# A change to a kernel

A Trainium2 kernel in raw Bass. Each change is traced through the code before it is run; then its result is given, and at the end why.

## The inputs

From the reference program:

~~~python
kernel_name = 'mk_adaln_attn_ffn_d1_seqx_r4_6fad38'
~~~

The reference program's inputs, by name, type and shape:

~~~text
x: float32 [64, 64, 512]
itok_B_0_7: int32 [64]
fside_8xS_0: float32 [8, 64]
itok_B_0_6: int32 [64]
L0_cond_weights: float32 [8, 64, 64]
L0_attn_WA: float32 [512, 256]
L0_attn_bA: float32 [256]
L0_attn_WB: float32 [256, 64]
L0_attn_bB: float32 [64]
L0_attn_WC: float32 [256, 1024]
L0_attn_bC: float32 [1024]
L0_attn_WUQ: float32 [128, 2048]
L0_attn_WUK: float32 [128, 2048]
L0_attn_WUV: float32 [128, 2048]
L0_attn_WZ: float32 [2048, 512]
L0_attn_bZ: float32 [512]
L0_cond2_W: float32 [512, 512]
L0_cond2_A: float32 [8, 16, 512]
L0_cond2_Bm: float32 [8, 512, 16]
L0_cond2_scalings: float32 [8]
L0_ffn_Wg: float32 [512, 4]
L0_ffn_bg: float32 [4]
L0_ffn_W1: float32 [4, 512, 2048]
L0_ffn_W2: float32 [4, 2048, 512]
~~~

## The kernel

This version passes the check below. Parts that the changes do not touch are left out, as marked.

~~~python
from contextlib import ExitStack
import numpy as np
import concourse.bass as bass
from concourse import mybir
F32 = mybir.dt.float32
F32R = mybir.dt.float32r
BF16 = mybir.dt.bfloat16
I32 = mybir.dt.int32
U32 = mybir.dt.uint32
ALU = mybir.AluOpType
ACT = mybir.ActivationFunctionType
AX = mybir.AxisListType.X
# ... lines 13 to 18 stand in the diff
TC = T // P
GB = 8
NG = B // GB
GT = GB * C
NPAIR = GT // P
NU = NH // 2
NTOK = B * C
NT = NTOK // P
NE, HID = 4, 2048
CAP = NTOK // NE
NCH = CAP // P
HC = HID // P
BITS = 3
# ... lines 32 to 39 stand in the diff
def const_columns():
    def rope(feature, size):
        theta = np.exp(-(feature // 2).astype(np.float32) / np.float32(size)
                       * np.log(np.float32(10000.0))).astype(np.float32)
        angle = (np.arange(1, C + 1, dtype=np.float32)[None] * theta[:, None]).astype(np.float32)
        sign = np.where(feature % 2 == 0, -1.0, 1.0).astype(np.float32)[:, None]
        return np.cos(angle), np.sin(angle) * sign
    p = np.arange(P)
    pairs = [rope(u * P + p, DR * NH) for u in range(NU)]
# ... lines 49 to 55 stand in the diff
        "before": p[:, None] < p[None], "iota": np.broadcast_to(p[None], (P, P)), "adapter": p[:, None] // RANK,
        "tile": np.broadcast_to(np.arange(NT)[None], (P, NT)),
        "fold": p[:, None] % NE == np.arange(NE)[None],
        "trial": np.broadcast_to(trial.view(np.float32), (P, CANDS * TRIALS)),
    }
def const_table(name):
    columns = const_columns()
    return np.concatenate([columns[n] for n in TABLES[name]], 1).astype(np.float32)
# ... lines 64 to 70 left out
def spread_weights(nc, K, dve, g, batches):
    for j in batches:
        h, n = j % 2, j // 2
        rows = slice(h * C, (h + 1) * C)
        s = dve.value_load(K["subj"][0:1, bass.ds(g * GB + j, 1)], min_val=0, max_val=NSUB - 1)
        nc.vector.tensor_copy(K["wblk"][rows, n, rows], K["wsub"][rows, bass.ds(s, 1), :].squeeze(1)
                              ).then_inc(K.sems["wblk_ready"], 1)
def absorb_weights(nc, K, A, W):
    HG = NH // 4
    with ExitStack() as ctx:
        def sb(name, shape, dt=F32):
            return ctx.enter_context(nc.sbuf_tensor(name, shape, dt))
        def bank(name):
            return ctx.enter_context(nc.psum_tensor(name, [P, 512], F32))
        def sem(name):
            return ctx.enter_context(nc.semaphore(name))
        up = {n: sb(f"up_{n}", [P, NH * DH]) for n in "qkv"}
        wz_own = sb("wz_raw", [P, 2, NPAIR, T])
        wz = (K["stage"], K["x_res"], wz_own[:, 0, :, :], wz_own[:, 1, :, :])
# ... lines 90 to 95 stand in the diff
        bank_m = [bank(f"w_m{i}") for i in range(4)]
        consts_in = sem("consts_in")
        up_in = {n: sem(f"up{n}_in") for n in "qkv"}
        up_more = [sem(f"up_in{i}") for i in range(1, HG)]
        wz_in = [sem(f"wz_in{i}") for i in range(HG)]
        small_in, wa_in, wc_in = sem("small_in"), sem("wa_in"), sem("wc_in")
# ... lines 102 to 105 left out
        s_hi, s_lo = sem("w_s_hi"), sem("w_s_lo")
        sum_mm = sem("w_sum_mm")
        zeroed = sem("w_zeroed")
        block = ctx.enter_context(nc.Block())
        wz_d = A["WZ"].rearrange("(h d) n -> d h n", d=DH)
        @block.sync
        def _(sp):
            sp.dma_start(K["always"][:, :], A["always"]).then_inc(consts_in, 16)
# ... lines 114 to 124 left out
                if i == 1:
                    sp.dma_start(wc[:, :, :], A["WC"].rearrange("(c p) n -> p c n", p=P)).then_inc(wc_in, 16)
            x_first = A["x"].rearrange("(g n j) c t -> g (j c) n t", n=NPAIR, j=2)[0]
            sp.wait_ge(m_mm, 4)
            sp.dma_start(K["stage"][:, :, :], x_first).then_inc(K.sems["x_in"], 16)
# ... lines 130 to 152 stand in the diff
                    if i >= 2:
                        act.wait_ge(a_mm if n == "q" else m_mm, i - 1 if n == "q" else 4 * (i - 1))
                    nc.scalar.copy(upT[n][:, i % 2, :], bank_t[n][:, :]).then_inc(t_ev[n], 1)
            transposed(0)
            for i in range(HG):
                if i + 1 < HG:
                    transposed(i + 1)
                act.wait_ge(a_mm, i + 1)
                nc.scalar.copy(W["Ah"][:, 512 * i:512 * i + 512], bank_a[:, :]).then_inc(a_hi, 1)
                for j in range(4):
                    act.wait_ge(m_mm, 4 * i + j + 1)
                    nc.scalar.copy(W["Mh"][:, 4 * i + j, :], bank_m[j][:, :]).then_inc(m_hi, 1)
                if i == 1:
                    act.wait_ge(wa_in, 16)
                    nc.scalar.copy(W["WAh"][:, :, :], wa[:, :, :]).then_inc(s_hi, 1)
                    act.wait_ge(wc_in, 16)
                    nc.scalar.copy(W["WCh"][:, :, :], wc[:, :, :]).then_inc(s_hi, 1)
# ... lines 170 to 177 stand in the diff
                                    ALU.subtract).then_inc(s_lo, 1)
            pool.wait_ge(s_hi, 2)
            nc.gpsimd.tensor_tensor(W["WCl"][:, :, :], wc[:, :, :], W["WCh"][:, :, :].bitcast(F32),
                                    ALU.subtract).then_inc(s_lo, 1)
            pool.wait_ge(s_hi, 3)
# ... lines 183 to 188 stand in the diff
                dve.wait_ge(t_mm["k"], i + 1)
                if i >= 2:
                    dve.wait_ge(a_mm, i - 1)
                nc.vector.tensor_copy(upT["k"][:, i % 2, :], bank_t["k"][:, :]).then_inc(t_ev["k"], 1)
            transposed(0)
            for i in range(HG):
# ... lines 195 to 197 left out
                nc.vector.tensor_tensor(W["Al"][:, 512 * i:512 * i + 512], bank_a[:, :],
                                        W["Ah"][:, 512 * i:512 * i + 512].bitcast(F32),
                                        ALU.subtract).then_inc(a_lo, 1)
                for j in range(4):
                    h = 4 * i + j
                    dve.wait_ge(m_hi, h + 1)
                    nc.vector.tensor_tensor(W["Ml"][:, h, :], bank_m[j][:, :], W["Mh"][:, h, :].bitcast(F32),
# ... lines 205 to 213 stand in the diff
        @block.tensor
        def _(pe):
            def transposes(i):
                for n in "qkv":
                    if i >= 1:
# ... lines 219 to 222 left out
                    for j in range(4):
                        h = 4 * i + j
                        last = nc.tensor.transpose(bank_t[n][:, j * P:(j + 1) * P], up[n][:, h * P:(h + 1) * P],
                                                   K.parts["ident"])
                    last.then_inc(t_mm[n], 1)
            pe.wait_ge(consts_in, 16)
            transposes(0)
            for i in range(HG):
# ... lines 231 to 243 left out
                pe.wait_ge(wz_in[i], 16)
                for j in range(4):
                    if i >= 1:
                        pe.wait_ge(m_lo, 4 * (i - 1) + j + 1)
                    nc.tensor.matmul(bank_m[j][:, :], upT["v"][:, s, j * P:(j + 1) * P], wz[i][:, j, :],
                                     start=True, stop=True).then_inc(m_mm, 1)
            pe.wait_ge(wa_in, 16)
            pe.wait_ge(t_ev["k"], HG)
            for i in range(2):
                for c in range(TC):
                    last = nc.tensor.matmul(bank_t["k"][:, 2 * i:2 * i + 2], wa[:, c, i * L:(i + 1) * L],
                                            K.parts["ones"][:, 0:2], start=c == 0, stop=c == TC - 1)
            last.then_inc(sum_mm, 1)
def lora_tiles(K):
    return (K["wblk"][:, :, :].rearrange("p n d -> p (n d)"),
            K["wsub"][:, :, :].rearrange("p n d -> p (n d)").rearrange("p (c n r) -> p c n r", c=TC, n=NADAPT))
HB = NH // 2
UB = NU // 2
STEPS = 2 * NPAIR
def attention(nc, K, A, W, out):
    with ExitStack() as ctx:
        def sb(name, shape, dt=F32):
            return ctx.enter_context(nc.sbuf_tensor(name, shape, dt))
        def bank(name):
            return ctx.enter_context(nc.psum_tensor(name, [P, 512], F32))
        def sem(name):
            return ctx.enter_context(nc.semaphore(name))
# ... lines 271 to 273 left out
        region = nc.sbuf_base
        kabs = sb("k_absorbed", [P, HB, GT])
        half_region = TC * GT * 4
        cond_h = nc.alloc_sbuf_tensor_at("cond_h", [P, TC, GT], F32R, offset=region)
        cond_l = nc.alloc_sbuf_tensor_at("cond_l", [P, TC, GT], F32R, offset=region + half_region)
        q32 = sb("q32", [P, GT])
        lat_h, lat_l = sb("lat_h", [P, 2, GT], F32R), sb("lat_l", [P, 2, GT], F32R)
        kv_tok = sb("kv_tok", [P, GB, L])
# ... lines 282 to 288 stand in the diff
        probT = sb("probT", [P, UB, P])
        mix_h = sb("mix_h", [P, 2, 2, UB, P], F32R)
        mix_l = sb("mix_l", [P, 2, 2, UB, P], F32R)
        kv32 = sb("kv32", [P, GT + C])
        assert nc.sbuf_base <= SMALL_AT
        lat32 = (kv32[:, 0:GT], q32[:, :])
        bank_p = [bank("bank_p0"), bank("bank_p1")]
        bank_s = ctx.enter_context(nc.psum_tensor("bank_s", [P, 2, 512], F32))
# ... lines 297 to 302 left out
        S.update((n, K.sems[n]) for n in ("x_in", "wblk_ready"))
        xres_in = K.xres_in
        x2_out = K.x2_out
        block = ctx.enter_context(nc.Block())
        x_d = A["x"].rearrange("(g n j) c t -> g (j c) n t", n=NPAIR, j=2)
        out_d = out.rearrange("(g n j) c t -> g (j c) n t", n=NPAIR, j=2)
        NR = NU + 1
# ... lines 310 to 343 left out
                    sp.wait_ge(x2_out[1], g * 32 + 32)
                    sp.dma_start(x_res[:, NPAIR - 1, :], x_d[g + 1, :, NPAIR - 1, :]).then_inc(xres_in[NPAIR - 1], 16)
            over_groups(sp, first, body)
        @block.gpsimd
        def _(pool):
# ... lines 349 to 356 stand in the diff
                nc.gpsimd.tensor_tensor(k_rope[:, :].rearrange("p (b t) -> p b t", b=GB),
                                        raw[:, 0, :].rearrange("p (b t) -> p b t", b=GB),
                                        K.parts["cosk"].unsqueeze(1).to_broadcast([P, GB, C]),
                                        ALU.mult).then_inc(S["cos_ev"], 1)
            def q_cos(g, u):
                pool.wait_ge(S["raw_ev"], g * NR + u + 2)
                cos = K.parts["cosq"][:, u * C:(u + 1) * C]
                nc.gpsimd.tensor_tensor(q_rope[:, u % UB, :].rearrange("p (b t) -> p b t", b=GB),
                                        raw[:, (u + 1) % 2, :].rearrange("p (b t) -> p b t", b=GB),
                                        cos.unsqueeze(1).to_broadcast([P, GB, C]), ALU.mult).then_inc(S["cos_ev"], 1)
            def gated(g, i):
                pool.wait_ge(S["inv_ev"], g * STEPS + i + 1)
                nc.gpsimd.tensor_tensor(prob[:, i % 2, :, :], prob[:, i % 2, :, :],
                                        rinv[:, :].unsqueeze(2).to_broadcast([P, HB, C]),
# ... lines 371 to 384 left out
            def body(g, more):
                gated(g, 2)
                residual_bias(g, 0)
                for u in range(UB, NU):
# ... lines 389 to 405 left out
        def _(act):
            def latent_bias(g):
                act.wait_ge(S["bias_mm"], g + 1)
                for i in range(2):
                    nc.scalar.activation(lat_bias[i][:, :], bank_p[0][:, :], ACT.Identity, bias=K["bA"][:, i:i + 1],
                                         scale=K["colsum"][:, i:i + 1]).then_inc(S["lb_ev"], 1)
            def cond_hi(g, c):
                act.wait_ge(S["cond_mm"], g * TC + c + 1)
                nc.scalar.copy(cond_h[:, c, :], bank_p[(c + 1) % 2][:, :]).then_inc(S["cond_hi"], 1)
            def latent_hi(g, i):
                act.wait_ge(S["lat_ev"], g * 2 + i + 1)
                nc.scalar.copy(lat_h[:, i, :], lat32[i]).then_inc(S["lat_hi"], 1)
            def kv_tokens(g, k):
                act.wait_ge(S["kvt_mm"], g * 2 + k + 1)
                nc.scalar.copy(kv_tok[:, 4 * k:4 * k + 4, :], bank_p[k][:, :].rearrange("p (n l) -> p n l", n=4)
                               ).then_inc(S["kvt_ev"], 1)
            def keys_raw(g):
                act.wait_ge(S["lat_ev"], g * 2 + 2)
                act.wait_ge(S["keys_mm"], g + 1)
                nc.scalar.activation(raw[:, 0, :], bank_p[1][:, :], ACT.Identity, bias=K["bB"][:, 0:1]
                                     ).then_inc(S["raw_ev"], 1)
            def q_raw(g, u):
                act.wait_ge(S["qr_mm"], g * NU + u + 1)
# ... lines 429 to 431 left out
                nc.scalar.activation(raw[:, (u + 1) % 2, :], bank_p[q_bank(u)][:, :], ACT.Identity, bias=K["bC"][:, u:u + 1]
                                     ).then_inc(S["raw_ev"], 1)
            def keys_absorbed(g, h):
                act.wait_ge(S["ka_mm"], g * NH + h + 1)
                nc.scalar.copy(kabs[:, h % HB, :], bank_p[key_bank(h)][:, :]).then_inc(S["ka_ev"], 1)
# ... lines 437 to 440 left out
            def prob_transposed(g, i):
                act.wait_ge(S["pt_mm"], g * STEPS + i + 1)
                nc.scalar.copy(probT[:, :, :], bank_t[:, :].rearrange("p (u q) -> p u q", u=UB)
                               ).then_inc(S["pt_ev"], 1)
            def mix_hi(g, i):
                for h in range(2):
                    act.wait_ge(S[("mix0_mm", "mix1_mm")[h]], g * STEPS + i + 1)
                    nc.scalar.copy(mix_h[:, i % 2, h, :, :], bank_m[h][:, :].rearrange("p (u q) -> p u q", u=UB)
# ... lines 449 to 465 left out
            def body(g, more):
# ... lines 467 to 473 left out
                for u in range(UB + 1, NU):
# ... lines 475 to 520 left out
        def _(dve):
            def cond_lo(g, c):
                dve.wait_ge(S["cond_hi"], g * TC + c + 1)
                nc.vector.tensor_tensor(cond_l[:, c, :], bank_p[(c + 1) % 2][:, :], cond_h[:, c, :].bitcast(F32),
                                        ALU.subtract).then_inc(S["cond_lo"], 1)
            def latent(g, i):
                dve.wait_ge(S["lb_ev"], g * 2 + 2)
                dve.wait_ge(S["lat_mm"], g * 2 + i + 1)
                nc.vector.tensor_tensor(lat32[i], bank_p[1 - i][:, :], lat_bias[i][:, :],
                                        ALU.add).then_inc(S["lat_ev"], 1)
            def wrap_keys(g):
                nc.vector.tensor_tensor(kv32[:, GT:GT + C], bank_p[1][:, 0:C], lat_bias[0][:, 0:C],
                                        ALU.add).then_inc(S["wrap_ev"], 1)
            def latent_lo(g, i):
                dve.wait_ge(S["lat_hi"], g * 2 + i + 1)
                nc.vector.tensor_tensor(lat_l[:, i, :], lat32[i], lat_h[:, i, :].bitcast(F32),
                                        ALU.subtract).then_inc(S["lat_lo"], 1)
            def turn(r, k, sin):
# ... lines 539 to 541 left out
                nc.vector.stream_shuffle(swapped[:, :], raw[:, k, :], [i ^ 1 for i in range(32)]
                                         ).then_inc(S["swap_ev"], 1)
                dve.wait_ge(S["swap_ev"], r + 1)
                v = swapped[:, :].rearrange("p (b t) -> p b t", b=GB)
                nc.vector.tensor_tensor(v, v, sin.unsqueeze(1).to_broadcast([P, GB, C]), ALU.mult
                                        ).then_inc(S["sin_ev"], 1)
                dve.wait_ge(S["sin_ev"], r + 1)
            def keys_rope(g):
                r = g * NR
                dve.wait_ge(S["lat_ev"], g * 2 + 2)
                turn(r, 0, K.parts["sink"])
                dve.wait_ge(S["cos_ev"], r + 1)
                nc.vector.tensor_tensor(k_rope[:, :], k_rope[:, :], swapped[:, :], ALU.add
                                        ).then_inc(S["rope_done"], 1)
            def queries_rope(g, u):
                r = g * NR + 1 + u
                turn(r, (u + 1) % 2, K.parts["sinq"][:, u * C:(u + 1) * C])
                dve.wait_ge(S["cos_ev"], r + 1)
                nc.vector.tensor_tensor(q_rope[:, u % UB, :], q_rope[:, u % UB, :], swapped[:, :], ALU.add
                                        ).then_inc(S["rope_done"], 1)
            def mix_lo(g, i):
                for h in range(2):
                    dve.wait_ge(S[("mix0_hi", "mix1_hi")[h]], g * STEPS + i + 1)
                    nc.vector.tensor_tensor(mix_l[:, i % 2, h, :, :], bank_m[h][:, :].rearrange("p (u q) -> p u q", u=UB),
                                            mix_h[:, i % 2, h, :, :].bitcast(F32), ALU.subtract
                                            ).then_inc(S[("mix0_lo", "mix1_lo")[h]], 1)
            def per_head(row):
                return row[:, :].unsqueeze(2).to_broadcast([P, HB, C])
            def less_max(g, i, first=False):
# ... lines 571 to 574 left out
                nc.vector.scalar_tensor_tensor(out=score[:, :, :].rearrange("p (h u) t -> p h (u t)", h=2),
                                               in0=bank_s[:, :, 0:UB * C], scalar=SCALE,
                                               in1=K.parts["mask"].unsqueeze(1).to_broadcast([P, 2, UB * C]),
# ... lines 578 to 581 left out
                nc.vector.tensor_tensor(score[:, :, :], score[:, :, :], per_head(rmax),
                                        ALU.subtract).then_inc(S["sub_ev"], 1)
# ... lines 584 to 673 left out
                x2_tile(g, 7)
            over_groups(dve, first, body)
        @block.tensor
        def _(pe):
            def bias_rows(g, first=False):
# ... lines 679 to 685 stand in the diff
                    pe.wait_ge(S["x_in"], g * 16 + 16)
                    pe.wait_ge(S["wblk_ready"], g * GB + GB)
                    if not first:
                        pe.wait_ge(S["ka_ev"], g * NH)
                elif c == 1:
# ... lines 691 to 693 left out
                for n in range(NPAIR):
                    last = nc.tensor.matmul(bank_p[(c + 1) % 2][:, n * P:(n + 1) * P], x_cond[:, n, c * P:(c + 1) * P],
                                            K["wblk"][:, n, :], start=True, stop=True)
                last.then_inc(S["cond_mm"], 1)
            def latent(g, i):
                if i == 0:
                    pe.wait_ge(S["cond_lo"], g * TC + TC)
                split_product(nc, bank_p[1 - i][:, :], [((W["WAh"][:, c, i * L:(i + 1) * L],
# ... lines 702 to 704 left out
            def kv_tokens(g):
                pe.wait_ge(S["wrap_ev"], g + 1)
                for k in range(2):
                    pe.wait_ge(S["ka_ev"], g * NH + HB - 1 + k)
                    for n in range(4):
                        b = 4 * k + n
                        last = nc.tensor.transpose(bank_p[k][:, n * P:(n + 1) * P], kv32[:, b * C:b * C + P],
                                                   K.parts["ident"])
                    last.then_inc(S["kvt_mm"], 1)
            def rope_keys(g):
                pe.wait_ge(S["lat_lo"], g * 2 + 2)
                pe.wait_ge(S["wrap_ev"], g + 1)
                split_product(nc, bank_p[1][:, :], [((W["WBh"][:, i, :, :].rearrange("p j d -> p (j d)"),
# ... lines 718 to 720 left out
            def q_rope_mm(g, u):
# ... lines 722 to 728 left out
                split_product(nc, bank_p[q_bank(u)][:, :], [((W["WCh"][:, i, cols], W["WCl"][:, i, cols]),
                                                         (lat_h[:, i, :], lat_l[:, i, :])) for i in range(2)]
                              ).then_inc(S["qr_mm"], 1)
            def keys_absorbed(g, h):
# ... lines 733 to 743 left out
                split_product(nc, bank_p[key_bank(h)][:, :], [((W["Ah"][:, cols], W["Al"][:, cols]),
                                                         (lat_h[:, 0, :], lat_l[:, 0, :]))]
                              ).then_inc(S["ka_mm"], 1)
            def scores(g, i, first=False):
# ... lines 748 to 753 left out
                half = [slice(j * C, (j + 1) * C) for j in range(2)]
                tok = [slice((2 * n + j) * C, (2 * n + j + 1) * C) for j in range(2)]
                for h in range(2):
                    for j in range(2):
                        nc.tensor.matmul(bank_s[half[j], h, 0:UB * C].rearrange("p (u t) -> p u t", u=UB), q32[:, tok[j]],
                                         kabs[:, :, tok[j]].rearrange("p (u h) t -> p h u t", h=2)[:, h, :, :],
                                         start=True, stop=False)
                for u in range(UB):
                    for h in range(2):
                        rows = slice(h * DR, (h + 1) * DR)
                        for j in range(2):
                            last = nc.tensor.matmul(bank_s[half[j], h, u * C:(u + 1) * C], q_rope[rows, u, tok[j]],
                                                    k_rope[rows, tok[j]], start=False, stop=u == UB - 1)
                last.then_inc(S["s_mm"], 1)
            def prob_transpose(g, i):
                pe.wait_ge(S["prob_ev"], g * STEPS + i + 1)
                pe.wait_ge(S["pt_ev"], g * STEPS + i)
                for u in range(UB):
                    last = nc.tensor.transpose(bank_t[:, u * P:(u + 1) * P],
                                               prob[:, i % 2, 2 * u:2 * u + 2, :].rearrange("p h k -> p (h k)"),
                                               K.parts["ident"])
                last.then_inc(S["pt_mm"], 1)
            def mix(g, i):
# ... lines 777 to 783 left out
                for j in range(2):
                    for h in range(2):
                        rows = slice(h * C, (h + 1) * C)
                        toks = slice(j * C, (j + 1) * C)
                        last[h] = nc.tensor.matmul(bank_m[h][:, :].rearrange("p (u q) -> p u q", u=UB)[:, :, toks],
                                                   kv_tok[rows, (2 * n + j - h) % GB, :], probT[rows, :, toks],
# ... lines 790 to 906 left out
CH = BT // P
# ... lines 908 to 921 left out
def routing(nc, K, A, x2, flat, R):
    with ExitStack() as ctx:
        def sb(name, shape, dt=F32):
            return ctx.enter_context(nc.sbuf_tensor(name, shape, dt))
        def bank(name):
            return ctx.enter_context(nc.psum_tensor(name, [P, 512], F32))
        def sem(name):
            return ctx.enter_context(nc.semaphore(name))
        NR = NADAPT * RANK
        EJ = NE * NT
        c = K.parts
        NV = 5
        w_raw = K["stage"]
        ROW = NT * NV * NCH // 2
# ... lines 936 to 941 left out
        logitT = sb("logitT", [2 * NE, GT])
        x_in_sb = (K["x_res"], K["rows"])
        HALF = TC * GT * 4
        half_at = {("h", 1): K["xh_at"] + HALF, ("l", 1): K["xl_at"] + HALF, ("h", 2): nc.sbuf_base}
        late_h = sb("xTh", [P, SLOTS - 2, TC, GT], F32R)
        half_at["h", 3] = half_at["h", 2] + HALF
        half_at["l", 2] = nc.sbuf_base
        late_l = sb("xTl", [P, SLOTS - 2, TC, GT], F32R)
        xTh = [K["xh"][:, k, :, :] for k in range(2)] + [late_h[:, k, :, :] for k in range(SLOTS - 2)]
        xTl = [K["xl"][:, k, :, :] for k in range(2)] + [late_l[:, k, :, :] for k in range(SLOTS - 2)]
        low32 = sb("low32", [NR, GT])
        lowh, lowl = sb("lowh", [NR, SLOTS, GT], F32R), sb("lowl", [NR, SLOTS, GT], F32R)
# ... lines 954 to 957 left out
        adapt, scal = sb("adapt", [P, B], I32), sb("scal", [P, 1])
        lora_sel = sb("lora_sel", [P, B])
# ... lines 960 to 967 left out
        ei = sb("ei", [P, NT, NE], I32)
        esum, einv = sb("esum", [P, NT]), sb("einv", [P, NT])
        gate, key = sb("gate", [P, NE, NT]), sb("key", [P, NE, NT])
        thr = sb("thr", [P, NE], I32)
        cand = sb("cand", [P, NE, CANDS], I32)
# ... lines 973 to 976 left out
        step_bits = sb("step_bits", [P, NE], I32)
# ... lines 978 to 985 left out
        pos = sb("pos", [P, NE, NT], I32)
        pos_lo, slot_lo, slot_hi = sb("pos_lo", [P, NE, NT], I32), sb("slot_lo", [P, NE, NT]), sb("slot_hi", [P, NE, NT])
# ... lines 988 to 992 left out
        lo_halves = [nc.alloc_sbuf_tensor_at(f"is_lo{slot}{half}", [P, 2, LQ, P], BF16, offset=half_at[half, slot])
                     for slot in (1, 2) for half in ("h", "l")]
        lo_free = (EARLY + 3) * NPAIR
        row = [nc.alloc_sbuf_tensor_at(f"row{e}", [P, NT, NV, NCH], BF16, offset=half_at["h", 3] + e * 4 * ROW)
# ... lines 997 to 1013 left out
        def _(sp):
            sp.dma_start(x_in_sb[1][:, :, :], x_d[group_of(1)]).then_inc(x_in[1], 16)
            with nc.allow_non_contiguous_dma(reason="small operands, once"):
                sp.dma_start(bg[:, :], A["bg"].partition_broadcast(P)).then_inc(S["a_in"], 16)
                sp.dma_start(adapt[:, :], A["adapt"].partition_broadcast(P)).then_inc(S["a_in"], 16)
                for n in range(NADAPT):
                    sp.dma_start(scal[n * RANK:(n + 1) * RANK, :],
                                 A["scalings"][n:n + 1].partition_broadcast(RANK)).then_inc(S["a_in"], 16)
# ... lines 1022 to 1047 left out
        def _(act):
            def copy(out, bk, ready, count, done):
                act.wait_ge(S[ready], count)
                nc.scalar.copy(out, bk).then_inc(S[done], 1)
# ... lines 1052 to 1056 left out
            def front(g):
# ... lines 1058 to 1063 left out
                nc.scalar.copy(lowh[:, s, :], low32[:, :]).then_inc(S["low_hi"], 1)
            def back_tile(n):
# ... lines 1066 to 1068 left out
                nc.scalar.copy(flat_sb[:, n % 4, :], bank_f[n % 2][:, :]).then_inc(S["fl_ev"], 1)
# ... lines 1070 to 1088 left out
        def _(dve):
# ... lines 1090 to 1095 left out
            def low_part(out, bk, hi, ready, count, done):
                dve.wait_ge(S[ready], count)
                v.tensor_tensor(out, bk, hi.bitcast(F32), ALU.subtract).then_inc(S[done], 1)
# ... lines 1099 to 1101 left out
            def front(g):
# ... lines 1103 to 1116 left out
                v.tensor_tensor(lowl[:, s, :], low32[:, :], lowh[:, s, :].bitcast(F32),
                                ALU.subtract).then_inc(S["low_lo"], 1)
            def logits_out(g):
                dve.wait_ge(S["lg_mm"], g + 1)
                v.tensor_tensor(logit[:, group_of(g) * NPAIR:(group_of(g) + 1) * NPAIR, :],
                                bank_l[:, 0:NPAIR * NE].rearrange("p (t e) -> p t e", e=NE),
                                bg[:, :].unsqueeze(1).to_broadcast([P, NPAIR, NE]), ALU.add).then_inc(S["lg_ev"], 1)
# ... lines 1124 to 1171 left out
                lambda: v.tensor_copy(ones_b[:, :], c["ones"]),
                lambda: v.tensor_copy(before_b[:, :], c["before"]),
# ... lines 1174 to 1180 left out
                lambda: v.tensor_copy(val[:, :, :, 1], c["part"].unsqueeze(2).to_broadcast([P, NE, NT])),
# ... lines 1182 to 1258 left out
        def _(pe):
            ident = c["ident"]
# ... lines 1261 to 1307 left out
            def logitsT(g):
# ... lines 1309 to 1313 left out
                parts = [(xTh[s][:, i, :], xTl[s][:, i, :]) for i in range(TC)] + [(lowh[:, s, :], lowl[:, s, :])]
# ... lines 1315 to 1350 left out
                nc.tensor.matmul(bank_l[:, 0:NE * CANDS], c["ones"], hit[:, :, :].rearrange("p e c -> p (e c)"),
                                 start=True, stop=True).then_inc(S["count_mm"], 1)
# ... lines 1353 to 1389 left out
def experts(nc, K, A, out, flat, R):
    with ExitStack() as ctx:
        def sb(name, shape, dt=F32):
            return ctx.enter_context(nc.sbuf_tensor(name, shape, dt))
        def bank(name):
            return ctx.enter_context(nc.psum_tensor(name, [P, 512], F32))
        def sem(name):
            return ctx.enter_context(nc.semaphore(name))
# ... lines 1398 to 1426 left out
        block = ctx.enter_context(nc.Block())
# ... lines 1428 to 1471 left out
        def _(pool):
            def w1_low(n, k, b, pair, chunk):
                pool.wait_ge(S["w1_hi"], n + 1)
                nc.gpsimd.tensor_tensor(w1l[:, k, :, :], w1_at(pair, chunk), w1h[:, k, :, :].bitcast(F32),
                                        ALU.subtract).then_inc(S["w1_lo"], 1)
            def w2_low(n, k, b, pair, chunk):
                pool.wait_ge(S["w2_hi"], n + 1)
                nc.gpsimd.tensor_tensor(w2l[:, k, :], w2_at(pair, chunk), w2h[:, k, :].bitcast(F32),
                                        ALU.subtract).then_inc(S["w2_lo"], 1)
# ... lines 1481 to 1489 left out
            def gather(b):
                pool.wait_ge(S["index_in"], b)
                take_waits(b, 0)
                for c in range(CH):
                    pool.indirect_dma_start(rows[:, c, :], None, flat,
                                            bass.IndirectOffsetOnAxis(ap=tok_in[:, c:c + 1], axis=0)
                                            ).then_inc(S["rows_in"], 16)
            def scatter(b, chunks):
# ... lines 1498 to 1501 left out
                for c in chunks:
                    pool.indirect_dma_start(out_rows, bass.IndirectOffsetOnAxis(ap=tok_out[:, c:c + 1], axis=0),
# ... lines 1504 to 1515 left out
            def body(b, more):
# ... lines 1517 to 1523 left out
                else:
# ... lines 1525 to 1530 left out
                    for c in range(CH):
                        pool.wait_ge(S["y_ev"], b * CH + c + 1)
                        pool.indirect_dma_start(out_rows, bass.IndirectOffsetOnAxis(ap=tok_out[:, c:c + 1], axis=0),
# ... lines 1534 to 1537 left out
        def _(act):
            def w1_high(n, k, b, pair, chunk):
                w_arrived(act, b, pair)
                nc.scalar.copy(w1h[:, k, :, :], w1_at(pair, chunk)).then_inc(S["w1_hi"], 1)
            def w2_high(n, k, b, pair, chunk):
                w_arrived(act, b, pair)
                nc.scalar.copy(w2h[:, k, :], w2_at(pair, chunk)).then_inc(S["w2_hi"], 1)
# ... lines 1545 to 1556 left out
            def x_high(b):
                for i in range(TC):
                    act.wait_ge(S["xt_mm"], (b - 1) * TC + i + 1)
                    nc.scalar.copy(xh[:, b % 2, i, :], bank_x[i % 2][:, :]).then_inc(S["xt_hi"], 1)
            def gated(b):
                act.wait_ge(S["y_mm"], b * HC + HC + Y0)
                out_free(act, b)
                for c in (0, 2):
                    nc.scalar.activation(y_sb[:, c, :], bank_y[c][:, :], ACT.Copy,
                                         scale=R["gate"][:, bass.ds(b * CH + c, 1)]).then_inc(S["y_ev"], 1)
# ... lines 1567 to 1572 left out
            def held(b):
# ... lines 1574 to 1584 left out
                for c in range(CH):
                    act.wait_ge(S["y_mm"], END - HELD + Y0 + c + 1)
                    nc.scalar.activation(y_sb[:, c, :], bank_y[c][:, :], ACT.Copy,
                                         scale=R["gate"][:, bass.ds(b * CH + c, 1)]).then_inc(S["y_ev"], 1)
# ... lines 1589 to 1603 left out
        def _(dve):
            def one(n, k, w1=None, w2=None):
# ... lines 1606 to 1610 left out
                nc.vector.tensor_tensor(hl[:, k, :], hid[:, k, :], hh[:, k, :].bitcast(F32),
                                        ALU.subtract).then_inc(S["h_lo"], 1)
            def index_in(b):
                nc.vector.tensor_copy(tok_in[:, :], R["token"][:, bass.ds(b * CH, CH)]).then_inc(S["index_in"], 1)
            def x_low(b):
                for i in range(TC):
                    dve.wait_ge(S["xt_hi"], (b - 1) * TC + i + 1)
                    nc.vector.tensor_tensor(xl[:, b % 2, i, :], bank_x[i % 2][:, :], xh[:, b % 2, i, :].bitcast(F32),
                                            ALU.subtract).then_inc(S["xt_lo"], 1)
            def gated(b):
                dve.wait_ge(S["y_mm"], b * HC + HC + Y0)
                for c in (1, 3):
                    nc.vector.tensor_scalar(y_sb[:, c, :], bank_y[c][:, :], R["gate"][:, bass.ds(b * CH + c, 1)],
# ... lines 1624 to 1627 left out
            def body(b, more):
# ... lines 1629 to 1635 left out
                nc.vector.tensor_copy(tok_out[:, :], R["token"][:, bass.ds(b * CH, CH)]).then_inc(S["index_out"], 1)
# ... lines 1637 to 1648 left out
        def _(pe):
# ... lines 1650 to 1677 left out
            def x_transposes(b, i):
                pe.wait_ge(S["rows_in"], b * CH * 16)
                for c in range(CH):
                    last = nc.tensor.transpose(bank_x[i % 2][:, c * P:(c + 1) * P], rows[:, c, i * P:(i + 1) * P],
                                               K.parts["ident"])
# ... lines 1683 to 1722 left out
def align(nc, ctx, name):
    short = -(-(-nc.sbuf_base // 32) * 32) % LINE
    if short:
        ctx.enter_context(nc.sbuf_tensor(f"pad_{name}", [1, short // 4], F32))
def load_table(nc, ctx, K, name):
    K[name] = ctx.enter_context(nc.sbuf_tensor(f"table_{name}", [P, sum(TABLES[name].values())], F32))
    at = 0
    for part, width in TABLES[name].items():
        K.parts[part] = K[name][:, at:at + width]
        at += width
def block_program(nc, A, out):
    with ExitStack() as ctx:
        K = Kept()
        K.parts = {}
        load_table(nc, ctx, K, "column")
# ... lines 1738 to 1746 stand in the diff
        K.x2_out = [ctx.enter_context(nc.semaphore(f"x2_out{k}")) for k in range(2)]
        for name, shape in (("x_res", [P, NPAIR, T]), ("wsub", [P, NSUB, C]), ("wblk", [P, NPAIR, P])):
            K[name] = ctx.enter_context(nc.sbuf_tensor(name, shape, F32))
        with ExitStack() as early:
            def eb(name, shape, dt=F32):
                return early.enter_context(nc.sbuf_tensor(name, shape, dt))
            load_table(nc, early, K, "attend")
            K.update(bZ=eb("bZ", [P, T]), k_rope=eb("k_rope", [P, GT]))
            W = dict(WAh=eb("WAh", [P, TC, 2 * L], F32R), WAl=eb("WAl", [P, TC, 2 * L], F32R),
                     WCh=eb("WCh", [P, 2, DR * NH], F32R), WCl=eb("WCl", [P, 2, DR * NH], F32R),
                     WBh=eb("WBh", [P, 2, 2, DR], F32R), WBl=eb("WBl", [P, 2, 2, DR], F32R),
# ... lines 1758 to 1766 stand in the diff
        flat = nc.dram_tensor("flat_dram", (NTOK, T), F32, kind="Internal").ap()
        R = dict(token=ctx.enter_context(nc.sbuf_tensor("slot_token", [P, NE * NCH], I32)),
                 gate=ctx.enter_context(nc.sbuf_tensor("slot_gate", [P, NE * NCH], F32)))
        align(nc, ctx, "late")
        K["rows"] = ctx.enter_context(nc.sbuf_tensor("rows", [P, CH, T], F32))
        for name in ("xh", "xl"):
            K[name + "_at"] = nc.sbuf_base
            K[name] = ctx.enter_context(nc.sbuf_tensor(name, [P, 2, TC, BT], F32R))
# ... lines 1775 to 1777 left out
_INS = {'x': 'x', 'subj': 'itok_B_0_7', 'fside': 'fside_8xS_0', 'adapt': 'itok_B_0_6', 'cond_weights': 'L0_cond_weights',
        'WA': 'L0_attn_WA', 'bA': 'L0_attn_bA', 'WB': 'L0_attn_WB', 'bB': 'L0_attn_bB', 'WC': 'L0_attn_WC',
        'bC': 'L0_attn_bC', 'WUQ': 'L0_attn_WUQ', 'WUK': 'L0_attn_WUK', 'WUV': 'L0_attn_WUV', 'WZ': 'L0_attn_WZ',
        'bZ': 'L0_attn_bZ', 'W': 'L0_cond2_W', 'A': 'L0_cond2_A', 'Bm': 'L0_cond2_Bm',
        'scalings': 'L0_cond2_scalings', 'Wg': 'L0_ffn_Wg', 'bg': 'L0_ffn_bg', 'W1': 'L0_ffn_W1', 'W2': 'L0_ffn_W2'}
def kernel(**inputs):
# ... lines 1784 to 1786 left out
    arrays = {f"in_{short}_dram": np.ascontiguousarray(inputs[name]) for short, name in _INS.items()}
    arrays.update({f"in_{name}_dram": const_table(name) for name in TABLES})
    args = {name[3:-5]: nc.dram_tensor(name, a.shape, mybir.dt.from_np(a.dtype), kind="ExternalInput").ap()
            for name, a in arrays.items()}
    out = nc.dram_tensor("out_0_dram", (B, C, T), F32, kind="ExternalOutput").ap()
# ... lines 1792 to 1794 left out
~~~

## The check

Each version is built for the chip and then run in the instruction-level simulator with its race detector on. The run must end, and the outputs must be finite and agree with the reference within bounds. A version can fail by a data race, a semaphore race, a deadlock, NaN or inf, wrong values, a read of memory that it has not written, or a refusal by the build. The simulator fills memory that was never written with NaN and refuses most reads of bytes that still belong to an earlier tile.

## Change 1, to the kernel above

~~~diff
--- before.py
+++ after.py
@@ -13,6 +13,7 @@
 P = 128
 B, C, T = 64, 64, 512
 NSUB, NADAPT, RANK = 8, 8, 16
+LOW = 32
 NH, DH, DR, L = 16, 128, 64, 128
 SCALE = float(np.float32((DH + DR) ** -0.5))
 MASKED = -1.0e30
@@ -32,8 +33,8 @@
 TRIALS = 30 // BITS
 CANDS = 2 ** BITS - 1
 TABLES = {
-    "always": {"ident": P, "ones": P},
-    "column": {"part": 1},
+    "always": {"ident": P},
+    "column": {"part": 1, "row": 1},
     "attend": {"mask": NU // 2 * C, "cosq": NU * C, "sinq": NU * C, "cosk": C, "sink": C},
     "route": {"before": P, "iota": P, "adapter": 1, "tile": NT, "fold": NE, "trial": CANDS * TRIALS},
 }
@@ -49,7 +50,7 @@
     cosk, sink = rope(p % DR, DR)
     trial = np.array([c << (BITS * (TRIALS - 1 - i)) for i in range(TRIALS) for c in range(1, CANDS + 1)], np.int32)
     return {
-        "ident": np.eye(P), "ones": np.ones((P, P)), "part": p[:, None],
+        "ident": np.eye(P), "part": p[:, None], "row": p[:, None] % LOW,
         "mask": np.tile(np.where(np.arange(C)[None] <= (p % C)[:, None], 0.0, MASKED), (1, NU // 2)),
         "cosq": np.concatenate([c for c, _ in pairs], 1), "sinq": np.concatenate([s for _, s in pairs], 1),
         "cosk": cosk, "sink": sink,
@@ -90,6 +91,7 @@
         wa = sb("wa_raw", [P, TC, 2 * L])
         wc = sb("wc_raw", [P, 2, DR * NH])
         wb = sb("wb_raw", [P, 2, DR])
+        fside = sb("fside_raw", [2 * LOW, C])
         upT = {n: sb(f"upT_{n}", [P, 2, 512]) for n in "qkv"}
         bank_t = {n: bank(f"w_t{n}") for n in "qkv"}
         bank_a = bank("w_a")
@@ -130,23 +132,25 @@
             sp.wait_ge(m_mm, 8)
             for t in range(NPAIR):
                 sp.dma_start(K["x_res"][:, t, :], x_first[:, t, :]).then_inc(K.xres_in[t], 16)
-        SMALL = 16 * 12
+        SMALL = 16 * 13
         @block.scalar
         def _(act):
             with nc.allow_non_contiguous_dma(reason="a few small vectors, once"):
-                act.dma_start(K["subj"][:, :], A["subj"].partition_broadcast(NSUB)).then_inc(small_in, 16)
+                act.dma_start(K["subj"][:, :], A["subj"].partition_broadcast(2 * LOW)).then_inc(small_in, 16)
                 for h in range(2):
                     act.dma_start(K["bB"][h * DR:(h + 1) * DR, :],
                                   A["bB"].rearrange("(p o) -> p o", o=1)).then_inc(small_in, 16)
                     act.dma_start(K["wsub"][h * C:(h + 1) * C, :, :],
                                   A["cond_weights"].rearrange("n c d -> c n d")).then_inc(small_in, 16)
-                act.dma_start(K["fside"][:, :], A["fside"]).then_inc(small_in, 16)
                 act.dma_start(wb[:, :, :], A["WB"].rearrange("(c p) n -> p c n", p=P)).then_inc(small_in, 16)
                 act.dma_start(K["bA"][:, :], A["bA"].rearrange("(c p) -> p c", p=P)).then_inc(small_in, 16)
                 act.dma_start(K["bC"][:, :], A["bC"].rearrange("(c p) -> p c", p=P)).then_inc(small_in, 16)
                 act.dma_start(K["bZ"][:, :], A["bZ"].partition_broadcast(P)).then_inc(small_in, 16)
                 act.dma_start(K["attend"][:, :], A["attend"]).then_inc(small_in, 16)
                 act.dma_start(K["column"][:, :], A["column"]).then_inc(small_in, 16)
+                act.wait_ge(zeroed, 1)
+                for h in range(2):
+                    act.dma_start(fside[h * LOW:h * LOW + NSUB, :], A["fside"]).then_inc(small_in, 16)
             def transposed(i):
                 for n in "qv":
                     act.wait_ge(t_mm[n], i + 1)
@@ -170,8 +174,11 @@
             act.wait_ge(small_in, SMALL)
             nc.scalar.copy(W["WBh"][:, :, :, :],
                            wb[:, :, :].unsqueeze(2).to_broadcast([P, 2, 2, DR])).then_inc(s_hi, 1)
+            nc.scalar.copy(K["fside"][:, :], fside[:, :]).then_inc(s_hi, 1)
         @block.gpsimd
         def _(pool):
+            nc.gpsimd.memset(fside[:, :], 0.0).then_inc(zeroed, 1)
+            nc.gpsimd.memset(K["ones"][:, :], 1.0).then_inc(zeroed, 1)
             nc.gpsimd.memset(K["wblk"][:, :, :], 0.0).then_inc(zeroed, 1)
             pool.wait_ge(s_hi, 1)
             nc.gpsimd.tensor_tensor(W["WAl"][:, :, :], wa[:, :, :], W["WAh"][:, :, :].bitcast(F32),
@@ -183,6 +190,9 @@
             nc.gpsimd.tensor_tensor(W["WBl"][:, :, :, :],
                                     wb[:, :, :].unsqueeze(2).to_broadcast([P, 2, 2, DR]),
                                     W["WBh"][:, :, :, :].bitcast(F32), ALU.subtract).then_inc(s_lo, 1)
+            pool.wait_ge(s_hi, 4)
+            nc.gpsimd.tensor_tensor(K["fside"][LOW:2 * LOW, :], fside[LOW:2 * LOW, :],
+                                    K["fside"][LOW:2 * LOW, :].bitcast(F32), ALU.subtract).then_inc(s_lo, 1)
         @block.vector
         def _(dve):
             def transposed(i):
@@ -205,9 +215,9 @@
                                             ALU.subtract).then_inc(m_lo, 1)
                 if i == 2:
                     dve.wait_ge(small_in, SMALL)
-                    nc.vector.tensor_scalar(K["sel"][:, :], K["subj"][:, :], K.parts["part"][0:NSUB, :], None,
+                    nc.vector.tensor_scalar(K["sel"][:, :], K["subj"][:, :], K.parts["row"][0:2 * LOW, :], None,
                                             ALU.is_equal).then_inc(zeroed, 1)
-                    dve.wait_ge(zeroed, 2)
+                    dve.wait_ge(zeroed, 4)
                     spread_weights(nc, K, dve, 0, range(GB))
             dve.wait_ge(sum_mm, 1)
             nc.vector.tensor_copy(K["colsum"][:, :], bank_t["k"][:, 0:4].rearrange("p (i two) -> p i two", two=2)[:, :, 0])
@@ -282,7 +292,7 @@
         q_rope = sb("q_rope", [P, UB, GT])
         raw, swapped = sb("rope_raw", [P, 2, GT]), sb("rope_swapped", [P, GT])
         lat_bias = (raw[:, 0, :], swapped)
-        bias_sel = swapped[0:NSUB, :].rearrange("n (b d) -> n b d", b=GB)
+        bias_sel = nc.alloc_sbuf_tensor_at("bias_sel", [2 * LOW, GB, C], F32R, offset=nc.sbuf_base - GT * 4)
         score = sb("score", [P, HB, C])
         prob = sb("prob", [P, 2, HB, C])
         rmax, rsum, rinv, wait_here = K["rmax"], K["rsum"], K["rinv"], K["here"]
@@ -349,8 +359,8 @@
             def bias_rows(g):
                 pool.wait_ge(S["rope_done"], g * NR)
                 nc.gpsimd.tensor_tensor(bias_sel[:, :, :],
-                                        K["sel"][:, bass.ds(g * GB, GB)].unsqueeze(2).to_broadcast([NSUB, GB, C]),
-                                        K["fside"][:, :].unsqueeze(1).to_broadcast([NSUB, GB, C]),
+                                        K["sel"][:, bass.ds(g * GB, GB)].unsqueeze(2).to_broadcast([2 * LOW, GB, C]),
+                                        K["fside"][:, :].bitcast(F32).unsqueeze(1).to_broadcast([2 * LOW, GB, C]),
                                         ALU.mult).then_inc(S["bias_sel_ready"], 1)
             def keys_cos(g):
                 pool.wait_ge(S["raw_ev"], g * NR + 1)
@@ -679,7 +689,7 @@
                 pe.wait_ge(S["bias_sel_ready"], g + 1)
                 if not first:
                     pe.wait_ge(S["ka_ev"], g * NH - 1)
-                nc.tensor.matmul(bank_p[0][:, :], K.parts["ones"][0:NSUB, :], bias_sel[:, :, :].rearrange("n b d -> n (b d)"),
+                nc.tensor.matmul(bank_p[0][:, :], K["ones"][0:2 * LOW, :], bias_sel[:, :, :].rearrange("n b d -> n (b d)"),
                                  start=True, stop=True).then_inc(S["bias_mm"], 1)
             def cond(g, c, first=False):
                 if c == 0:
@@ -1738,9 +1748,11 @@
         for name, shape in (("wg", [P, TC, NE]), ("bias", [P, 5])):
             K[name] = ctx.enter_context(nc.sbuf_tensor(name, shape, F32))
         K.update(bA=K["bias"][:, 0:2], bB=K["bias"][:, 2:3], colsum=K["bias"][:, 3:5])
-        K["subj"] = ctx.enter_context(nc.sbuf_tensor("subj", [NSUB, B], I32))
+        K["subj"] = ctx.enter_context(nc.sbuf_tensor("subj", [2 * LOW, B], I32))
         align(nc, ctx, "front")
         load_table(nc, ctx, K, "always")
+        K["ones"] = ctx.enter_context(nc.sbuf_tensor("ones", [P, P], F32R))
+        K.parts["ones"] = K["ones"][:, :].bitcast(F32)
         K["stage"] = ctx.enter_context(nc.sbuf_tensor("stage", [P, NPAIR, T], F32))
         K.sems = {n: ctx.enter_context(nc.semaphore(n)) for n in ("x_in", "wblk_ready", "w_in", "pair0_in", "rows_in")}
         K.xres_in = [ctx.enter_context(nc.semaphore(f"xres_in{t}")) for t in range(NPAIR)]
@@ -1758,9 +1770,9 @@
                      Ah=eb("Ah", [P, NH * L], F32R), Al=eb("Al", [P, NH * L], F32R),
                      Mh=eb("Mh", [P, NH, T], F32R), Ml=eb("Ml", [P, NH, T], F32R))
             at = SMALL_AT
-            for name, shape in (("fside", [NSUB, C]), ("sel", [NSUB, B]), ("bC", [P, NU]),
+            for name, shape in (("fside", [2 * LOW, C]), ("sel", [2 * LOW, B]), ("bC", [P, NU]),
                                 ("rmax", [P, HB]), ("rsum", [P, HB]), ("rinv", [P, HB]), ("here", [1, 1])):
-                K[name] = nc.alloc_sbuf_tensor_at(name, shape, F32, offset=at)
+                K[name] = nc.alloc_sbuf_tensor_at(name, shape, F32R if name == "fside" else F32, offset=at)
                 at += -(-shape[1] * 4 // 32) * 32
             absorb_weights(nc, K, A, W)
             attention(nc, K, A, W, out)
~~~

### Trace

1. The diff in order.
- `LOW = 32` is added.
- Tables: `ones` leaves "always", `row` joins "column".
- Absorb block: new SBUF `fside_raw` [64, 64].
- Scalar queue: `SMALL` goes from 12 to 13 DMAs, `subj` is broadcast to 64 rows, and two `fside` DMAs follow `wait_ge(zeroed, 1)`. A fourth `s_hi` copy is added.
- Pool: memsets of `fside` and `K["ones"]`, each +1 on `zeroed`, then a low-part subtract after `s_hi` 4.
- Vector: `sel` uses `row`, and the wait becomes `zeroed` 4.
- Attention: `bias_sel` becomes an F32R alias over `swapped`. The Pool product and the PE bias matmul take 64 rows.
- Allocation: `subj`, `ones`, `fside` and `sel` change shape, dtype or home.

2. Does `small_in` reach `SMALL`? The DMAs are subj 1, four in the `h` loop, wb, bA, bC, bZ, attend and column, which is 11. The two into `fside_raw` make 13, and 13 * 16 = 208 = `SMALL`. The old count was 1 + 4 + 7 = 12, so both agree.

3. Can `zeroed` be met by the wrong increments? Pool gives three in order: `fside`, `ones`, `wblk`. Each Pool core takes its share of one instruction before the next, and completion needs all eight cores, so value 1 belongs to the `fside` memset. Vector's increment comes after `wait_ge(small_in, SMALL)`, which needs the two `fside` DMAs, which themselves follow `zeroed` 1. It cannot supply the first unit. Vector's `wait_ge(zeroed, 4)` needs 3 + 1, so all are in. There is no deadlock, because Pool's first three instructions wait for nothing.

4. Is the raw `fside` complete before it is copied? The memset covers partitions 0..63. The DMAs fill 0..7 and 32..39 after `zeroed` 1. The copy on Scalar stands after `act.wait_ge(small_in, SMALL)`, so full DMA completion precedes it. All 64 rows are written, and rows 8..31 and 40..63 are zero.

5. Is the split right? `s_hi` counts WAh 1, WCh 2, WBh 3, fside 4. Pool waits for 4 and rewrites rows 32..63 with raw minus rounded. That is elementwise in place, with all operands at partition 32. Rows 0..31 stay high. `sel[p, b]` is `subj[b] == p % 32`. The column table is [128, 2] on both sides, and its DMA is covered by `small_in`. For subject 5, rows 5 and 37 are selected, so the ones matmul adds high(5) + low(5). The values agree with the old full-precision sum to within the split's residue.

6. Does `bias_sel` lie on `swapped`? `rope_swapped` is the last allocation before the alias and takes GT * 4 = 512 * 4 = 2048 bytes. `nc.sbuf_base - GT * 4` is its start, and 8 * 64 * 4 = 2048 bytes match. Pool writes it after `rope_done` at `g * NR`: at g = 0 nothing earlier is needed, and at g = 1 all nine rope results of group 0 are done. PE reads after `bias_sel_ready` g+1. Scalar's `latent_bias` overwrites `swapped` only after `bias_mm` g+1. The wider rows 0..63 fall under the same waits.

7. Operand legality: Pool touches only SBUF here. The bias matmul takes F32R on both sides, K = 64 and one 512-column bank. The low part and the product are written through F32R outputs, as `WAl` is. `K["ones"]` is an F32R tensor filled by memset. The Trainium skill does not say anything about a memset of that dtype, and 1.0 is exact in any float format.

8. Space: the absorb block gains 256 bytes for `fside_raw`. The `ones` bytes only move, and `column` grows 4 bytes before an `align`. In bytes:
- Locals: 24576 + 16384 + 4096 + 8192 + 512 + 256 + 12288 = 66304.
- Weights: 16384 + 65536 + 8192 + 16384 + 2048 = 108544.
- attend, bZ and k_rope: 9728.
- The kept front tensors: about 21.9 KB.

The sum is about 206.5 thousand against about 212,800, so more than 5 KiB is left. `fside` and `sel` at `SMALL_AT` keep 256 bytes per partition each.

9. Who writes `ones` before each read? Formerly the "always" DMA did, and PE's `wait_ge(consts_in, 16)` covered it. Now the only writer is Pool: `memset(K["ones"][:, :], 1.0).then_inc(zeroed, 1)`. The first reader is in the absorb block on PE: `matmul(bank_t["k"][:, 2 * i:2 * i + 2], wa[...], K.parts["ones"][:, 0:2], ...)`. The waits in front of it are `wa_in` 16 and `t_ev["k"]` HG = 4. Neither is a Pool semaphore. Is there an indirect chain?

10. Chain through Scalar: it waits only `zeroed` >= 1, and step 3 gives that unit to the `fside` memset. The `ones` memset is the second instruction and may still be running. So `t_ev["q"]`, `a_hi` and `m_hi` carry no order after it.

11. Chain through Vector: it waits `zeroed` 4 inside `if i == 2`, after the `m_lo` increments of that trip. `t_ev["k"]` value 4 comes from the fourth call of `transposed`. The body of the loop head is left out, but `transposed(0)` stands before it as on Scalar, so by the same pattern `transposed(3)` is called at the head of trip 2, before that wait. It also cannot come much later, since PE's trip 3 needs upT. PE's trip 3 waits `m_lo` >= 4 * 2 + j + 1, so 9..12. Those are issued for h = 8..11 in Vector's trip 2, again before `dve.wait_ge(zeroed, 4)`. Vector's trip-3 results, which would follow the wait, are 4 on `a_lo` and 13..16 on `m_lo`, and no printed PE line waits for them.

12. Other Pool signals: `s_lo` is incremented by Pool after `ones`, but no printed line waits for it. The omitted PE lines 219 to 222 and 231 to 243 cannot be read. They are unchanged, and in the old code `ones` needed no Pool semaphore. Nothing printed orders the memset before the column-sum matmuls. In time the memset is very early and the matmuls are late, so the value would normally be 1.0, but the accesses remain unordered.

13. Other readers of `ones`: the bias matmul and the routing reads are in later blocks. The bias matmul also waits `bias_sel_ready`, a Pool increment that comes after the memset. Those close.

14. Weighing: the counts, split, alias and space all close. What stays open is PE's read of `K.parts["ones"]` in the absorb block against Pool's memset, whose semaphore PE never waits for and whose order arrives by no printed chain. The forecast is a data race reported on `ones`. The remaining doubt is an omitted wait, or a detector that credits Scalar's `zeroed` wait with later increments.

Verdict before the run: it fails with a data race (chance of passing: 27 in 100).

### Result

The version was refused by the build.

~~~text
AssertionError: memset: ap has dtype dt.float32r, which MEMSET cannot write (the compiler back end fails NEFF generation with NCC_IXCG864, an ISA check); memset a float32 bitcast of the access pattern instead, ap.bitcast(dt.float32), which fills it with the constant's float32 bits (a float32r matmul truncates the low 12 mantissa bits of whatever the tile holds)
  line 1804, in kernel: block_program(nc, args, out)
  line 1777, in block_program: absorb_weights(nc, K, A, W)
  line 178, in absorb_weights: @block.gpsimd
  line 181, in _: nc.gpsimd.memset(K["ones"][:, :], 1.0).then_inc(zeroed, 1)
~~~

## Trying a fix

The message refuses a memset whose access pattern has dtype float32r. Its line 181 is Pool's `nc.gpsimd.memset(K["ones"][:, :], 1.0)`, and change 1 made `ones` an F32R tensor. Step 7 weighed only whether 1.0 is exact, not whether MEMSET can write the dtype. The memsets of `fside` and `wblk` target F32 tensors and are legal. The repair can write the same bytes through an F32 view; the bias matmul keeps its F32R operand, and 1.0 has no low mantissa bits to lose. The refusal also hid the open read of step 9: no printed wait orders PE's column sums after this memset. PE must wait `zeroed` 4, because 2 could be met by the `fside` memset plus Vector's `sel` increment.

~~~diff
--- before.py
+++ after.py
@@ -179,5 +179,5 @@
         def _(pool):
             nc.gpsimd.memset(fside[:, :], 0.0).then_inc(zeroed, 1)
-            nc.gpsimd.memset(K["ones"][:, :], 1.0).then_inc(zeroed, 1)
+            nc.gpsimd.memset(K["ones"][:, :].bitcast(F32), 1.0).then_inc(zeroed, 1)
             nc.gpsimd.memset(K["wblk"][:, :, :], 0.0).then_inc(zeroed, 1)
             pool.wait_ge(s_hi, 1)
@@ -260,4 +260,5 @@
             pe.wait_ge(wa_in, 16)
             pe.wait_ge(t_ev["k"], HG)
+            pe.wait_ge(zeroed, 4)
             for i in range(2):
                 for c in range(TC):
~~~

The F32 view removes the refused dtype without moving a byte. `zeroed` receives exactly three Pool increments and one from Vector, so PE's wait for 4 covers the `ones` memset. Vector's increment does not need the column sums, so no cycle arises. The remaining risk is a later refusal that this one hid, in the F32R alias `bias_sel`, the in-place low part, or F32R matmul reads of memset bytes. Space is unchanged, so passing is likelier than not. Chance of passing: 75 in 100.

The patched version failed with a data race.

~~~text
RaceCondition: Serialization hazard (Pool instruction with Q7 core 2 reading SBUF partitions 32-47 then Pool instruction with Q7 core 0 reading SBUF partitions 32-47): the earlier instruction is Pool instruction #11 and engine Pool is only synchronized with Pool instructions through #5 when the current instruction issues; two Q7 cores both reading, or both writing, the same 16 SBUF partitions at the same time can corrupt data and hang the Pool engine (seen on trn2 hardware). Make the Pool engine wait for the earlier instruction's completion before it issues the current one.
Earlier instruction:
I-178 :  PL TensorTensor wait:S[w_s_hi]>=3 out=[dt.float32r@WBl_set:[[256, 128], [1, 256]]] in=[dt.float32@wb_raw_set:[[128, 128], [64, 2], [0, 2], [1, 64]], dt.float32@WBh_set:[[256, 128], [1, 256]]] op=AluOpType.subtract  update:S[w_s_lo]++1
Current instruction:
[cut]
~~~

### A second try, on top of the first

The run shows the memset refusal gone; a second fault that it hid now appears. Pool counts its Q7 cores from the operand's start partition. I-178, Pool instruction #11, is the `WBl` subtract with 128 partitions from 0, so core 2 reads 32-47. The current instruction is cut, but change 1's `K["fside"][LOW:2 * LOW, :]` subtract starts at 32, where core 0 reads 32-47. `pool.wait_ge(s_hi, 4)` orders it after Scalar's copy only, and Scalar's copies do not wait for `s_lo`. Step 5 passed the operands without comparing start partitions. `s_lo` counts Pool's WAl, WCl and WBl, so waiting for 3 supplies the missing order. As a precaution towards the next Pool instruction, likely again from partition 0, a wait for `s_lo` 4 follows the subtract.

~~~diff
--- before.py
+++ after.py
@@ -192,6 +192,8 @@
                                     W["WBh"][:, :, :, :].bitcast(F32), ALU.subtract).then_inc(s_lo, 1)
             pool.wait_ge(s_hi, 4)
+            pool.wait_ge(s_lo, 3)
             nc.gpsimd.tensor_tensor(K["fside"][LOW:2 * LOW, :], fside[LOW:2 * LOW, :],
                                     K["fside"][LOW:2 * LOW, :].bitcast(F32), ALU.subtract).then_inc(s_lo, 1)
+            pool.wait_ge(s_lo, 4)
         @block.vector
         def _(dve):
~~~

Pool now issues the shifted subtract only after `WBl` has completed, and leaves the block only after the shifted subtract has completed. The printed `s_lo` increments are Pool's four in program order, so neither wait can block on a later instruction. The risk is an unprinted `s_lo` increment, or a later fault in the F32R alias or the bias product, which starts at partition 0 like its neighbours. The build already accepted those forms, so passing is likely. Chance of passing: 84 in 100.

The patched version passed the check.

The patched version passed, so the check confirms the fault cured with the change kept; it was not run on a chip. No run tested PE's wait alone. `pool.wait_ge(s_lo, 4)` rests on a guess at left-out lines. The reason given for `zeroed` 4 rules out only 2. A count of 3 would already include `ones`, but by the printed lines the fourth increment would then be ordered neither after PE's wait nor after all the increments that it counted, which is a semaphore race. PE's sums now also wait for `wblk` and `sel`.

## Why change 1 failed

A memset may not write a float32r access pattern; the rule comes from the build's message. In the earlier kernel `ones` was an F32 table column filled by DMA, so no memset of it existed, and the two other printed memsets in the block write F32 tensors.

The second fault has its own rule. Each Q7 core takes 16 partitions counted from the operand's start partition, and program order does not hold one core back until another has finished its share of the instruction before. The message is cut at its current instruction; that this is the `fside` subtract is read from the code, where it is the only Pool instruction of this block that starts at partition 32. Before the change the printed Pool instructions of this block all started at partition 0, so each core kept to the same partitions throughout.

On a chip. The build refuses this version, so no program exists and nothing reaches a chip.

The trace in hindsight. Step 7 went wrong. It stated that `K["ones"]` "is an F32R tensor filled by memset" and then moved on because "1.0 is exact in any float format". That answers a question about the value, not whether MEMSET accepts a float32r output. Step 14 then left the point out of the open risks. The likening of outputs to `WAl` covers `tensor_tensor`, not memset.

Step 5 noted "all operands at partition 32" and checked that the operands agree with one another, but not with the Pool instruction in front. Step 14 then counted the split among the points that close. The first try missed this as well.

Steps 9 to 12 named another fault, PE reading `ones` with no printed order after Pool's memset. The build stopped first, and the first try added a wait on PE, so no run shows whether that race was real. The patched version does not have it. The byte sums of step 8 and the counts of steps 2 and 3 recount correctly.

To carry over. When a change makes a tile F32R, check each instruction that writes it for that output dtype, memset first. An exactly representable constant does not make the instruction legal.
